# A change to a kernel

A Trainium2 kernel in raw Bass. Each change is traced through the code before it is run; then its result is given, and at the end why.

## The inputs

From the reference program:

~~~python
kernel_name = 'mk_recurrent_d2_jaxref_r8_415e50'
~~~

The reference program's inputs, by name, type and shape:

~~~text
L0_attn_x: float32 [8, 512, 128]
L0_attn_Wg: float32 [128, 128]
L0_attn_bg: float32 [128]
L0_attn_Wv: float32 [128, 128]
L0_attn_bv: float32 [128]
L0_attn_Wd: float32 [128, 128]
L0_attn_bd: float32 [128]
L0_ffn_macro_w: float32 [128, 4]
L0_ffn_micro_w: float32 [4, 128, 2]
L0_ffn_gate_w: float32 [8, 128, 256]
L0_ffn_up_w: float32 [8, 128, 256]
L0_ffn_down_w: float32 [8, 256, 128]
L1_attn_Wq: float32 [128, 128]
L1_attn_bq: float32 [128]
L1_attn_Wk: float32 [128, 128]
L1_attn_bk: float32 [128]
L1_attn_Wv: float32 [128, 128]
L1_attn_bv: float32 [128]
L1_attn_Wo: float32 [128, 128]
L1_attn_bo: float32 [128]
L1_ffn_gate_w: float32 [8, 128]
L1_ffn_w1: float32 [8, 128, 128]
L1_ffn_w2: float32 [8, 128, 128]
L1_ffn_w3: float32 [8, 128, 128]
L1_ffn_w1s: float32 [1, 128, 128]
L1_ffn_w2s: float32 [1, 128, 128]
L1_ffn_w3s: float32 [1, 128, 128]
~~~

## The kernel

This version passes the check below. Parts that the changes do not touch are left out, as marked.

~~~python
import math
from contextlib import ExitStack
import concourse.bass as bass
from concourse import mybir
ALU = mybir.AluOpType
ACT = mybir.ActivationFunctionType
AX_X = mybir.AxisListType.X
F32 = mybir.dt.float32
I32 = mybir.dt.int32
U32 = mybir.dt.uint32
F32R = mybir.dt.float32r
P = 128
SEQS = 8
TPS = 4
SEQ = TPS * P
TILES = SEQS * TPS
PARTS = 2
PSEQ = (3, 5)
PT = tuple(n * TPS for n in PSEQ)
P0 = (0, PT[0])
GROUPS = 4
EPG = 2
F0 = 256
FULL = PT[0] - GROUPS + 1
FT = TILES + GROUPS - 1
SORTED = FT
ROWS_AT = FULL
Y_FIRST = PT[0] + GROUPS
Y_TILES = (0, Y_FIRST, SORTED)
ZEROED = SORTED + SORTED % 2
STEPS = 11
ROW = P + EPG
HC = EPG * F0 // P
E1 = 8
TOPK1 = 2
PAIRS = E1 // 2
W13 = 2 * E1 * P
W13S = W13 + 2 * P
UNITS = E1 + 1
SLOTS = 2 * UNITS
GU0 = EPG * F0
D0 = HC * P
NR = GROUPS + GROUPS * EPG
T_GY = (21, 27)
# ... lines 45 to 50 stand in the diff
MASKED_AT = (1, 3, 5, 6)
FIRST_SCORES_AT = (5, 6, 7, 8)
FIRST_MASKED_AT = (6, 7, 8, 9)
RING = 3
LN_EPS = 1e-5
TOPK_EPS = 1e-9
ATT_EPS = 1e-6
MAGIC = float(1 << 23)
C_ID, C_LOWER, C_CAUSAL, C_ONES = (i * P for i in range(4))
C_FALL = C_CAUSAL + SEQ
C_TILE = C_FALL + E1
C_BEFORE = C_TILE + FT
CONSTS = C_BEFORE + E1 * E1
def gated_recurrent_moe_two_layers(
    nc, x, consts, router0, attn0_w, attn0_b, gate_up0, down0,
    attn1_w, attn1_b, wo1, bo1, w13, w2, out,
):
    ctx = ExitStack()
    with ctx:
        def sb(name, shape, dt=F32):
            return ctx.enter_context(nc.sbuf_tensor(name, shape, dt))
        def sem(name):
            return ctx.enter_context(nc.semaphore(name))
        sorted_rows = nc.dram_tensor("sorted_rows", [ZEROED * P, ROW], F32, kind="Internal").ap()
        sorted_y = nc.dram_tensor("sorted_y", [SORTED * P, P], F32, kind="Internal").ap()
        x_t = x.rearrange("b (t p) d -> b p t d", p=P)
        out_t = out.rearrange("b (t p) d -> b p t d", p=P)
        rows_t = sorted_rows.rearrange("(n p) c -> p n c", p=P)
        y_t = sorted_y.rearrange("(n p) c -> p n c", p=P)
        score_rows = nc.dram_tensor("score_rows", [2, TPS * E1, P], F32, kind="Internal").ap()
        ps = ctx.enter_context(nc.psum_tensor("ps", [P, 8, 512], F32))
        cst = sb("cst", [P, CONSTS])
        ident = cst[:, C_ID:C_ID + P]
# ... lines 84 to 88 left out
        a0b = sb("a0b", [P, 3])
        a0bh = sb("a0bh", [P, 3])
# ... lines 91 to 101 left out
        zero_rows = sb("zero_rows", [P, 2 * ROW])
# ... lines 103 to 105 left out
        sorted_sb = sb("sorted_sb", [P, ROWS_AT + TILES, ROW])
# ... lines 107 to 109 left out
        sT = sb("sT", [P, TILES, P])
# ... lines 111 to 191 left out
        td, scan, w13_round, of = in_one_place(
            [[("td", [P, 2, SEQ], F32), ("scan", [P, 2, SEQ], F32)]],
# ... lines 194 to 199 left out
        names = """dummy_set warm ident_in consts_in attn0_in attn1_in experts0_in down0_in experts1_in zeroed zero_tile pool_const
            chain vars rstd_at rstds normed_act normed_dve turned xnT_ready routed scored
            counted placed tot_out slots_ready group_ready bias0_ready bias1_ready
            rec_mm rec_act rec_keep rec_x rec_scan rec_turned rec_out fused fused_out
# ... lines 204 to 220 left out
        def normed_by(eng, q):
            if q in ON_DVE:
                eng.wait_ge(s["normed_dve"], ON_DVE.index(q) + 1)
            else:
                eng.wait_ge(s["normed_act"], q + 1 - sum(d < q for d in ON_DVE))
        def seq_of(tiles, q):
            return tiles[:, bass.ds(q * TPS, TPS), :]
# ... lines 228 to 231 left out
        def _(sp):
# ... lines 233 to 236 left out
            sp.dma_start(ident, consts[:, C_ID:C_ID + P]).then_inc(s["ident_in"], 16)
            sp.dma_start(r0[:, :], router0).then_inc(s["ident_in"], 16)
# ... lines 239 to 242 left out
            sp.dma_start(a0w[:, :], attn0_w).then_inc(s["attn0_in"], 16)
            sp.dma_start(a0b[:, :], attn0_b).then_inc(s["attn0_in"], 16)
# ... lines 245 to 247 left out
            sp.wait_ge(s["zero_tile"], 1)
            sp.dma_start(sorted_rows.rearrange("(p n r) c -> p n (r c)", p=P, r=2),
                         zero_rows[:, :].unsqueeze(1).broadcast_to([P, ZEROED // 2, 2 * ROW])).then_inc(s["zeroed"], 16)
# ... lines 251 to 297 left out
        def _(pool):
            pool.memset(minus_half[:, :], -0.5).then_inc(s["pool_const"], 1)
            pool.memset(zero_rows[:, :], 0.0).then_inc(s["zero_tile"], 1)
# ... lines 301 to 305 left out
            for q in range(SEQS):
# ... lines 307 to 310 left out
                pool.tensor_tensor(nmr[:, part], nmr[:, part], rstd[:, part], ALU.mult).then_inc(s["rstds"], 1)
# ... lines 312 to 334 left out
            def normalised(k):
# ... lines 336 to 339 left out
                for t in range(TPS):
                    last = pool.tensor_scalar(xn1[:, t, :], xa[:, TPS * k + t, :], mv1[:, t, 0:1], rstd1[:, t:t + 1],
                                              ALU.subtract, ALU.mult)
# ... lines 343 to 352 left out
            def hidden1(j, e):
                pool.wait_ge(s["m_sg"], UNITS * j + e + 1)
                pool.wait_ge(s["m_free"], SLOTS * j + 2 * e + 2)
                pool.tensor_tensor(gu[:, e % RING, 1, :], gu[:, e % RING, 0, :], gu[:, e % RING, 1, :],
                                   ALU.mult).then_inc(s["m_h"], 1)
            def result1(j):
                pool.wait_ge(s["m_of"], j + 1)
                pool.tensor_tensor(seq_of(xa, j), of[:, :].rearrange("p (t d) -> p t d", d=P), seq_of(xa, j),
                                   ALU.add).then_inc(s["m_xo"], 1)
            pool.wait_ge(s["rec_turned"], SEQS)
            pool.wait_ge(s["rec_scan"], SEQS)
# ... lines 364 to 393 left out
                if j < PSEQ[1]:
                    gather(PSEQ[0] + j, slice(2, 4))
                hidden1(j, 7)
                hidden1(j, 8)
        @block.scalar
        def _(act):
            act.wait_ge(s["dummy_set"], 1)
            nc.scalar.activation(dummy[:, 1:2], dummy[:, 0:1], ACT.Silu).then_inc(s["warm"], 1)
            def normalise(q):
                act.wait_ge(s["rstds"], q + 1)
                for t in range(TPS * q, TPS * (q + 1)):
                    last = nc.scalar.activation(rows[:, t, 0:P], xa[:, t, :], ACT.Identity, bias=nmr[:, t:t + 1],
                                                scale=rstd[:, t:t + 1])
                last.then_inc(s["normed_act"], 1)
            def xnT_out(q):
                act.wait_ge(s["turned"], q + 1)
                nc.scalar.copy(xnT[:, q * SEQ:(q + 1) * SEQ], ps[:, XN_BANKS[q], :]).then_inc(s["xnT_ready"], 1)
            def router_tanh(h):
                act.wait_ge(s["routed"], sum(PSEQ[:h + 1]))
                wait(act, "counted", h)
                nc.scalar.activation(th_r[:, 0:PT[h], :], ps[:, 7, 0:PT[h] * NR].rearrange("p (t r) -> p t r", r=NR),
                                     ACT.Tanh, scale=0.5).then_inc(s["scored"], 1)
            def rec_tanh(q):
                par = q % 2
                act.wait_ge(s["rec_mm"], q + 1)
                wait(act, "rec_scan", q - 1)
                nc.scalar.activation(td[:, par, :], ps[:, 3 * par + 2, :], ACT.Tanh, bias=a0bh[:, 2:3],
                                     scale=0.5).then_inc(s["rec_keep"], 1)
                nc.scalar.activation(tg[:, par, :], ps[:, 3 * par, :], ACT.Tanh, bias=a0bh[:, 0:1], scale=0.5)
                nc.scalar.activation(tv[:, par, :], ps[:, 3 * par + 1, :], ACT.Tanh,
                                     bias=a0b[:, 1:2]).then_inc(s["rec_act"], 1)
                act.wait_ge(s["rec_keep"], 2 * q + 1)
                nc.scalar.activation(td[:, par, :], td[:, par, :], ACT.Identity, bias=half[:, 0:1],
# ... lines 427 to 433 stand in the diff
            act.wait_ge(s["pool_const"], 5)
            normalise(0)
# ... lines 436 to 455 stand in the diff
            round_w0(1)
            rec_tanh(2)
            rec_out(0)
            round_w0(2)
            rec_tanh(3)
            rec_out(1)
            round_w0(3)
            for q in range(4, SEQS):
                rec_tanh(q)
                rec_out(q - 2)
            def sxT_out(n, par):
                act.wait_ge(s["f_turned"], n + 1)
                nc.scalar.copy(sx_round[:, par, :], ps[:, 7, 0:P]).then_inc(s["f_xT"], 1)
            def gate_silu(n, par):
                act.wait_ge(s["f_gate"], n + 1)
                wait(act, "f_h", n - 1)
                nc.scalar.activation(sg0[:, par, :], ps[:, par, :], ACT.Silu).then_inc(s["f_sg"], 1)
            def h0T_late(n):
                act.wait_ge(s["f_hT"], n + 1)
                nc.scalar.copy(h0T[:, n % 2, :], ps[:, 4, :]).then_inc(s["f_hTs"], 1)
            def result_late(n):
                act.wait_ge(s["f_down"], n + 1)
                nc.scalar.copy(sorted_sb[:, n, 0:P], ps[:, 6, 0:P]).then_inc(s["f_y"], 1)
            def late_slot(n):
                gate_silu(n, n % 2)
                if n + 1 < SORTED:
                    sxT_out(n + 1, 1 - n % 2)
                if n > 0:
                    h0T_late(n - 1)
                if n > 1:
                    result_late(n - 2)
            def gy_silu(k):
                act.wait_ge(gathered[k], 16 * TPS)
                wait(act, "c_var", k)
                nc.scalar.activation(gy[:, :].rearrange("p (t d) -> p t d", d=P), seq_of(ya, k), ACT.Silu).then_inc(s["c_gy"], 1)
            def xn1T_out(k, bank):
                act.wait_ge(s["c_turned"], k + 1)
                wait(act, "c_k", k)
                wait(act, "c_rest", k)
                nc.scalar.copy(xn1T[:, :], ps[:, bank, :]).then_inc(s["c_xT"], 1)
            def round_of(k):
                act.wait_ge(s["c_xT"], k + 1)
                wait(act, "m_gu", SLOTS * (k - 1))
                nc.scalar.copy(xc_round[k % 2][:, :], xn1T[:, :]).then_inc(s["c_round"], 1)
            def relu(k, i, bank):
                act.wait_ge(s[("c_q", "c_k")[i]], k + 1)
                wait(act, "c_qkT", 2 * k)
                nc.scalar.activation(relu_qk[:, i, :], ps[:, bank, :], ACT.Relu, bias=a1b[:, i:i + 1])
                nc.scalar.activation(exp_qk[:, i, :], ps[:, bank, :], ACT.Relu, bias=a1bn[:, i:i + 1],
                                     scale=-1.0).then_inc(s["c_relu"], 1)
            def softmax_exp(k):
                act.wait_ge(s["c_lgm"], k + 1)
                nc.scalar.activation(e1[:, :, :], lg[:, :, :], ACT.Exp).then_inc(s["c_exp"], 1)
            def feature_exp(k):
                act.wait_ge(s["c_relu"], 2 * (k + 1))
                nc.scalar.activation(exp_qk[:, :, :], exp_qk[:, :, :], ACT.Exp, scale=-1.0).then_inc(s["c_expq"], 1)
            def scoreT_out(k, bank):
                act.wait_ge(s["c_scoreT"], k + 1)
                wait(act, "score_stored", 16 * k)
                nc.scalar.copy(scoreT[:, :], ps[0:TPS * E1, bank, 0:P]).then_inc(s["c_scoreT_out"], 1)
            def unit_silu(j, e):
                if e == 0:
                    act.wait_ge(s["m_gu"], SLOTS * j + 1)
                    wait(act, "m_h", E1 * (j - 1) + 6)
                    nc.scalar.activation(gu[:, 0, 0, :], ps[:, BANKS[0], :], ACT.Silu).then_inc(s["m_sg"], 1)
                else:
                    act.wait_ge(s["m_free"], SLOTS * j + 2 * e + 1)
                    nc.scalar.activation(gu[:, e % RING, 0, :], gu[:, e % RING, 0, :], ACT.Silu).then_inc(s["m_sg"], 1)
            def final_silu(j):
# ... lines 525 to 537 stand in the diff
                    gy_silu(0)
                if n == T_GY[1]:
                    gy_silu(1)
                if n == T_TURN:
                    xn1T_out(0, 5)
                    round_of(0)
                if n == T_TURN + 3:
                    softmax_exp(0)
                if n == T_TURN + 4:
                    relu(0, 0, 5)
                if n == T_TURN + 6:
                    relu(0, 1, 5)
            h0T_late(SORTED - 1)
            result_late(SORTED - 2)
            result_late(SORTED - 1)
            feature_exp(0)
            act.wait_ge(s["f_h"], SORTED)
            for j in range(SEQS):
                k = j + 1
                for u in range(SLOTS):
                    if u == 0:
                        unit_silu(j, 0)
                    if u % 2 and u > 2:
                        unit_silu(j, u // 2)
                    if u == 4 and j > 0:
                        final_silu(j - 1)
                    if j == 0:
                        if u == 1:
                            xn1T_out(1, 2)
                        if u == 4:
                            relu(1, 0, 2)
                        if u == 5:
                            relu(1, 1, 5)
                        if u == 6:
                            softmax_exp(1)
                            feature_exp(1)
                        if u == 12:
                            scoreT_out(1, 4)
                    if u == 1 and 0 < j < SEQS - 1:
                        softmax_exp(k)
                        feature_exp(k)
                    if u == (1 if j == 0 else 5) and k < SEQS:
                        round_of(k)
                    if u == 6 and 0 < j < SEQS - 1:
                        scoreT_out(k, 2)
                    if k + 1 < SEQS:
                        if u == 3:
                            gy_silu(k + 1)
                        if u == 13:
                            xn1T_out(k + 1, 6)
                        if u == 15:
                            relu(k + 1, 0, 6)
                        if u == 16:
                            relu(k + 1, 1, 5)
            act.wait_ge(s["m_y"], UNITS * SEQS)
            act.wait_ge(s["m_gfT"], SEQS - 1)
            for i in range(2):
                c = slice(i * 2 * P, (i + 1) * 2 * P)
# ... lines 596 to 602 stand in the diff
                    pe.wait_ge(s["xnT_ready"], q if q > 3 else 1)
                for t in range(TPS):
                    last = pe.transpose(ps[:, XN_BANKS[q], t * P:(t + 1) * P], rows[:, TPS * q + t, 0:P], ident)
                last.then_inc(s["turned"], 1)
            def route(q):
                h = part_of(q)
                pe.wait_ge(s["xnT_ready"], q + 1)
                wait(pe, "tot_out", h)
                for t in range(TPS * q, TPS * (q + 1)):
                    c = (t - P0[h]) * NR
                    last = pe.matmul(ps[:, 7, c:c + NR], xnT[:, t * P:(t + 1) * P], r0[:, :], start=True, stop=True)
                last.then_inc(s["routed"], 1)
            def place(h):
                pe.wait_ge(s["counted"], h + 1)
                if h == 0:
                    pe.wait_ge(s["consts_in"], 16)
                pe.wait_ge(s["scored"], h + 1)
                pe.matmul(ps[:, 7, 0:GROUPS], lower, cum[:, :, PT[h] - 1], start=True, stop=True)
                pe.matmul(ps[:, 7, GROUPS:2 * GROUPS], ones, cum[:, :, PT[h] - 1], start=True, stop=True).then_inc(s["placed"], 1)
            def rec_project(q):
                par = q % 2
                wait(pe, "rec_act", q - 1)
                for i in (2, 0, 1):
                    last = pe.matmul(ps[:, 3 * par + i, :], a0w[:, i * P:(i + 1) * P],
                                     xnT[:, q * SEQ:(q + 1) * SEQ], start=True, stop=True)
                last.then_inc(s["rec_mm"], 1)
            def rec_turn(q):
# ... lines 630 to 636 stand in the diff
                pe.wait_ge(s["bias1_ready"], 1)
# ... lines 638 to 672 stand in the diff
            at_hand = [pe.alloc_register(f"at_hand{par}") for par in range(2)]
            behind = [pe.alloc_register(f"behind{par}") for par in range(2)]
            def group_of(reg):
                return pe.snap(reg, min_val=0, max_val=(GROUPS - 1) * D0)
            def in_parts(bank, par, c):
                pe.matmul(bank, sx_round[:, par, :], w0_round[:, c], start=True, stop=False)
                pe.matmul(bank, sx_rest[:, par, :], w0_round[:, c], start=False, stop=False)
                return pe.matmul(bank, sx_round[:, par, :], w0_rest[:, c], start=False, stop=True)
            def gate(n, par):
                g = group_of(at_hand[par])
                pe.wait_ge(s["f_xr"], n + 1)
                in_parts(ps[:, par, :], par, bass.ds(g * (2 * GU0 // D0), GU0)).then_inc(s["f_gate"], 1)
            def up(n, par):
                g = group_of(at_hand[par])
                in_parts(ps[:, 2 + par, :], par, bass.ds(g * (2 * GU0 // D0) + GU0, GU0)).then_inc(s["f_up"], 1)
            def down(n, par):
                g = group_of(behind[par])
                pe.wait_ge(s["f_hTs"], n + 1)
                wait(pe, "f_y", n)
                for c in range(HC):
                    last = pe.matmul(ps[:, 6, 0:P], h0T[:, par, c * P:(c + 1) * P],
                                     w0d[:, bass.ds(g + c * P, P)], start=(c == 0), stop=(c == HC - 1))
                last.then_inc(s["f_down"], 1)
            def turn_rows_late(n):
                pe.transpose(ps[:, 7, 0:P], sorted_sb[:, n, 0:P], ident).then_inc(s["f_turned"], 1)
            def turn_h0_late(n):
                pe.wait_ge(s["f_h"], n + 1)
                for c in range(HC):
                    last = pe.transpose(ps[:, 4, c * P:(c + 1) * P], h0[:, n % 2, c * P:(c + 1) * P], ident)
                last.then_inc(s["f_hT"], 1)
            def late_slot(n):
                par = n % 2
                gate(n, par)
# ... lines 706 to 715 left out
            def turn_xn1(k, bank):
                pe.wait_ge(s["c_xn"], k + 1)
                for t in range(TPS):
                    last = pe.transpose(ps[:, bank, t * P:(t + 1) * P], xn1[:, t, :], ident)
# ... lines 720 to 731 left out
            def turn_scores(k, bank):
                pe.wait_ge(s["c_scores"], k + 1)
                pe.transpose(ps[0:TPS * E1, bank, 0:P], score[:, :, :].rearrange("p e t -> p (e t)"),
                             ident).then_inc(s["c_scoreT"], 1)
# ... lines 736 to 743 left out
                        pe.wait_ge(s["c_scoreT_out"], j + 2)
                for c in range(TPS):
                    o = (c % 2) * (P + 1)
                    for sr in range(c + 1):
                        last = pe.matmul(ps[:, (2, 5)[c // 2], o:o + P + 1], at[:, sr, c * P:(c + 1) * P], vo[:, j % 2, sr, :],
                                         start=(sr == 0), stop=(sr == c))
                last.then_inc(s["c_num"], 1)
            def gate_up(j, u):
                e, part = divmod(u, 2)
                n = SLOTS * j + u
                if u == 0:
                    pe.wait_ge(s["c_rest"], j + 1)
                c = W13 + part * P if e == 0 else 4 * P * ((e - 1) // 2) + 2 * P * part + P * ((e - 1) % 2)
                c = slice(c, c + P)
                wait(pe, "m_free", n - RING + 1)
                bank = ps[:, BANKS[u % RING], :]
                par = j % 2
                pe.matmul(bank, w13_round[:, c], xc_round[par][:, :], start=True, stop=False)
                pe.matmul(bank, w13_round[:, c], xc_rest[par][:, :], start=False, stop=False)
                pe.matmul(bank, w13_rest[:, c], xc_round[par][:, :], start=False, stop=True).then_inc(s["m_gu"], 1)
            def unit_down(j, e):
                if e == 0:
                    wait(pe, "m_gf", j)
                    pe.wait_ge(s["m_free"], SLOTS * j + 2)
                else:
                    pe.wait_ge(s["m_h"], E1 * j + e)
                w = (e + E1) % UNITS
                pe.matmul(ps[:, 3, :], w2s[:, w * P:(w + 1) * P], gu[:, e % RING, 1, :],
                          start=(e == 0), stop=(e == E1)).then_inc(s["m_y"], 1)
            def turn_result(j, part=slice(0, TPS), bank=4):
                for t in range(part.start, part.stop):
                    last = pe.transpose(ps[:, bank, t * P:(t + 1) * P], gf[:, t * P:(t + 1) * P], ident)
                last.then_inc(s["m_gfT"], 1)
# ... lines 777 to 792 stand in the diff
                    pe.wait_ge(s["group_ready"], PARTS)
                    pe.wait_ge(sorted_in[1], 16)
# ... lines 795 to 800 stand in the diff
                    pe.wait_ge(s["c_round"], 1)
                    values(0, 0, 5)
                if n == T_TURN + 2:
                    pe.wait_ge(s["c_lg"], 1)
                    values(0, 1, 5)
                if n == T_TURN + 3:
                    pe.wait_ge(s["c_lg"], 2)
                    query(0, 5)
                if n == T_TURN + 5:
                    pe.wait_ge(s["c_relu"], 1)
                    key(0, 5)
                if n == T_TURN + 7:
                    pe.wait_ge(s["c_relu"], 2)
                    turn_scores(0, 5)
            down(SORTED - 2, SORTED % 2)
            turn_h0_late(SORTED - 1)
            down(SORTED - 1, 1 - SORTED % 2)
            pe.wait_ge(s["f_y"], SORTED)
            pe.wait_ge(s["w13_split"], 2 * (PAIRS + 1))
            for j in range(SEQS):
                k = j + 1
                for u in range(SLOTS):
                    gate_up(j, u)
                    if j > 0 and u in (1, 3):
                        unit_down(j - 1, E1 - 1 + u // 2)
                    if u >= 5 and u % 2:
                        unit_down(j, (u - 5) // 2)
                    if j == 0:
                        if u == 0:
                            turn_xn1(1, 2)
                        if u == 2:
                            values(1, 0, 5)
                            values(1, 1, 6)
# ... lines 834 to 883 left out
        def _(dve):
# ... lines 885 to 890 left out
            def stats(q):
                tiles = range(TPS * q, TPS * (q + 1))
                dve.wait_ge(x_in[q], 16)
                for t in tiles:
                    last = nc.vector.bn_stats(st[:, t, :], xa[:, t, :])
                link(last)
                for t in tiles:
                    last = nc.vector.bn_aggr(mv[:, t, :], st[:, t, :])
                link(last)
                nc.vector.tensor_scalar(nmr[:, tiles.start:tiles.stop], mv[:, tiles.start:tiles.stop, 0], -1.0, None, ALU.mult)
                nc.vector.tensor_scalar(var[:, tiles.start:tiles.stop], mv[:, tiles.start:tiles.stop, 1], LN_EPS, None,
                                        ALU.add).then_inc(s["vars"], 1)
            def groups(h):
# ... lines 904 to 907 left out
                link(nc.vector.tensor_scalar(sc, th_r[:, 0:n, :], 0.5, 0.5, ALU.mult, ALU.add))
                link(nc.vector.tensor_reduce(best[:, 0:n], macro, AX_X, ALU.max))
                link(nc.vector.tensor_tensor(oh, macro, best[:, 0:n].unsqueeze(2).broadcast_to(to_groups), ALU.is_ge))
                link(nc.vector.tensor_tensor(oh, oh, fall[:, E1 - GROUPS:E1].unsqueeze(1).broadcast_to(to_groups), ALU.mult))
                link(nc.vector.tensor_reduce(best_e[:, 0:n], oh, AX_X, ALU.max))
                link(nc.vector.tensor_tensor(oh, oh, best_e[:, 0:n].unsqueeze(2).broadcast_to(to_groups), ALU.is_equal))
                for g in range(GROUPS):
                    last = nc.vector.tensor_tensor_scan(cum[:, g, 0:n], ones[:, 0:n], ohg[:, 0:n, g], 0.0, ALU.mult, ALU.add)
                last.then_inc(s["counted"], 1)
            def usable(h):
# ... lines 918 to 925 left out
                link(nc.vector.tensor_tensor(mf, mf, b, ALU.mult))
            def weights_of_groups(h):
# ... lines 928 to 930 left out
                link(nc.vector.tensor_tensor(us, us, mfac[:, 0:n].unsqueeze(2).broadcast_to([P, n, GROUPS]), ALU.mult))
                link(nc.vector.tensor_tensor(us, us, ohg[:, 0:n, :], ALU.mult))
                link(nc.vector.tensor_tensor(uw[:, 0:n, :, :], micro,
                                             us.unsqueeze(3).broadcast_to([P, n, GROUPS, EPG]), ALU.mult))
                nc.vector.tensor_reduce(rows[:, P0[h]:P0[h] + n, P:ROW], uw[:, 0:n, :, :].rearrange("p t g e -> p t e g"),
# ... lines 936 to 943 left out
            def full_bases():
                link(nc.vector.tensor_scalar(ntile[:, :], total, 1.0 / P, (P / 2 - 0.5) / P, ALU.mult, ALU.subtract))
                link(nc.vector.tensor_scalar(ntile[:, :], ntile[:, :], MAGIC, MAGIC, ALU.add, ALU.subtract))
                link(nc.vector.tensor_tensor_scan(ends[:, :], ones[:, 0:GROUPS], ntile[:, :], 0.0, ALU.mult, ALU.add))
                nc.vector.tensor_scalar(limit[:, :], ends[:, :], float(P), None, ALU.mult)
                nc.vector.tensor_tensor(jump[:, :], group_no, ends[:, :], ALU.subtract)
                link(nc.vector.tensor_tensor(base[:, :], ends[:, :], ntile[:, :], ALU.subtract))
                nc.vector.tensor_scalar(jump[:, :], jump[:, :], full_tiles, float(P), ALU.add, ALU.mult)
                link(nc.vector.scalar_tensor_tensor(base[:, :], base[:, :], float(P), before, ALU.mult, ALU.add))
                link(nc.vector.tensor_scalar(base[:, :], base[:, :], 1.0, None, ALU.subtract))
            def left_over():
                link(nc.vector.scalar_tensor_tensor(left[:, :], ntile[:, :], -float(P), total, ALU.mult, ALU.add))
                nc.vector.tensor_scalar(limit[:, :], group_no, full_tiles, float(P), ALU.add, ALU.mult)
# ... lines 957 to 960 left out
            def last_bases():
                link(nc.vector.tensor_tensor(ntile[:, :], total, left[:, :], ALU.add))
                link(nc.vector.tensor_scalar(ntile[:, :], ntile[:, :], 1.0 / P, (P / 2 + 0.5) / P, ALU.mult, ALU.subtract))
                link(nc.vector.tensor_scalar(ntile[:, :], ntile[:, :], MAGIC, MAGIC, ALU.add, ALU.subtract))
                link(nc.vector.tensor_scalar(ntile[:, :], ntile[:, :], 0.0, None, ALU.max))
                link(nc.vector.tensor_tensor_scan(ends[:, :], ones[:, 0:GROUPS], ntile[:, :], 0.0, ALU.mult, ALU.add))
# ... lines 967 to 970 left out
                link(nc.vector.tensor_scalar(jump[:, :], jump[:, :], GROUPS - 1.0, float(P), ALU.add, ALU.mult))
                nc.vector.tensor_scalar(steps[:, 2 * GROUPS:STEPS], ends[:, 0:GROUPS - 1], steps[:, 2 * GROUPS - 1:2 * GROUPS],
                                        None, ALU.add)
            def slots(h):
# ... lines 975 to 979 left out
                link(nc.vector.tensor_tensor(b, b, jump[:, :].unsqueeze(2).broadcast_to(to), ALU.mult))
                link(nc.vector.tensor_tensor(w, w, b, ALU.add))
                link(nc.vector.tensor_tensor(w, w, ohg[:, 0:n, :].rearrange("p t g -> p g t"), ALU.mult))
                link(nc.vector.tensor_reduce(slot_f[:, 0:n], w.rearrange("p g t -> p t g"), AX_X, ALU.add))
                nc.vector.tensor_copy(slot[:, P0[h]:P0[h] + n], slot_f[:, 0:n]).then_inc(s["slots_ready"], 1)
            def groups_of_tiles(first, stop, bounds, weights):
                n = stop - first
                to = [1, n, bounds.shape[1]]
                p = past[0:1, 0:n, 0:bounds.shape[1]]
                link(nc.vector.tensor_tensor(p, cst[0:1, C_TILE + first:C_TILE + stop].unsqueeze(2).broadcast_to(to),
                                             bounds.unsqueeze(1).broadcast_to(to), ALU.is_ge))
                link(nc.vector.tensor_tensor(p, p, weights.unsqueeze(1).broadcast_to(to), ALU.mult))
                link(nc.vector.tensor_reduce(group_f[:, 0:n], p, AX_X, ALU.add))
                nc.vector.tensor_copy(group[:, first:stop], group_f[:, 0:n]).then_inc(s["group_ready"], 1)
            def rec_scan(q):
                par = q % 2
                dve.wait_ge(s["rec_act"], q + 1)
                nc.vector.scalar_tensor_tensor(tg[:, par, :], tg[:, par, :], 1.0, tv[:, par, :],
                                               ALU.add, ALU.mult).then_inc(s["rec_x"], 1)
                dve.wait_ge(s["rec_x"], q + 1)
                dve.wait_ge(s["rec_keep"], 2 * q + 2)
                wait(dve, "rec_turned", q - 1)
                nc.vector.tensor_tensor_scan(scan[:, par, :], td[:, par, :], tg[:, par, :], 0.0,
                                             ALU.mult, ALU.add).then_inc(s["rec_scan"], 1)
            def rest_of_w0(g):
                dve.wait_ge(s["w0_rounded"], g + 1)
                c = slice(2 * GU0 * g, 2 * GU0 * (g + 1))
                nc.vector.tensor_tensor(w0_rest[:, c], w0_raw[:, c], w0_round[:, c].bitcast(F32),
                                        ALU.subtract).then_inc(s["w0_split"], 1)
            def normalise(q):
                dve.wait_ge(s["rstds"], q + 1)
                for t in range(TPS * q, TPS * (q + 1)):
                    last = nc.vector.tensor_scalar(rows[:, t, 0:P], xa[:, t, :], rstd[:, t:t + 1], nmr[:, t:t + 1],
                                                   ALU.mult, ALU.add)
                last.then_inc(s["normed_dve"], 1)
            stats(0)
            stats(1)
# ... lines 1017 to 1035 stand in the diff
            left_over()
            dve.wait_ge(s["attn1_in"], 16 * 4)
            nc.vector.tensor_scalar(a1bn[:, :], a1b[:, 0:2], -1.0, None, ALU.mult)
            nc.vector.tensor_scalar(bv_cols[:, :], ones, a1b[:, 2:3], None, ALU.mult).then_inc(s["bias1_ready"], 1)
            rec_scan(0)
            groups(1)
            usable(1)
            weights_of_groups(1)
            rec_scan(1)
            counts(1)
# ... lines 1046 to 1056 stand in the diff
            def rest_of_rows(n, par):
                dve.wait_ge(s["f_xT"], n + 1)
                nc.vector.tensor_tensor(sx_rest[:, par, :], ps[:, 7, 0:P], sx_round[:, par, :].bitcast(F32),
                                        ALU.subtract).then_inc(s["f_xr"], 1)
            def hidden_late(n):
                par = n % 2
                dve.wait_ge(s["f_sg"], n + 1)
                wait(dve, "f_hT", n - 1)
                dve.wait_ge(s["f_up"], n + 1)
                for e in range(EPG):
                    c = slice(e * F0, (e + 1) * F0)
                    last = nc.vector.scalar_tensor_tensor(h0[:, par, c], sg0[:, par, c], sorted_sb[:, n, P + e:P + e + 1],
                                                          ps[:, 2 + par, c], ALU.mult, ALU.mult)
                last.then_inc(s["f_h"], 1)
            def late_slot(n):
                par = n % 2
                if n + 1 < SORTED:
                    rest_of_rows(n + 1, 1 - par)
                hidden_late(n)
            g3 = gy[:, :].rearrange("p (t d) -> p t d", d=P)
            def gated(k):
                dve.wait_ge(s["c_gy"], k + 1)
                link(nc.vector.tensor_tensor(g3, g3, seq_of(sT, k), ALU.mult))
            def added(k):
                link(nc.vector.scalar_tensor_tensor(seq_of(xa, k), g3, 0.5, seq_of(xa, k), ALU.mult, ALU.add))
            def stats1(k):
                for t in range(TPS):
                    last = nc.vector.bn_stats(st1[:, t, :], xa[:, TPS * k + t, :])
                link(last)
            def variances(k):
                wait(dve, "c_xn", k)
                for t in range(TPS):
                    last = nc.vector.bn_aggr(mv1[:, t, :], st1[:, t, :])
# ... lines 1090 to 1092 left out
                dve.wait_ge(s["c_v"], 2 * k + pair + 1)
                wait(dve, "c_num", k - 1)
                wait(dve, "c_exp", k)
                two = ps[:, bank, 0:2 * (P + E1)].rearrange("p (t c) -> p t c", c=P + E1)
                nc.vector.tensor_tensor(vo[:, k % 2, 2 * pair:2 * pair + 2, 0:P], two[:, :, 0:P],
                                        bv_wo[:, :].unsqueeze(1).broadcast_to([P, 2, P]), ALU.add)
                nc.vector.tensor_copy(lg[:, 2 * pair:2 * pair + 2, :], two[:, :, P:P + E1]).then_inc(s["c_lg"], 1)
            def below_max(k):
                dve.wait_ge(s["c_lg"], 2 * (k + 1))
                link(nc.vector.tensor_reduce(rm[:, :], lg[:, :, :], AX_X, ALU.max))
                nc.vector.tensor_tensor(lg[:, :, :], lg[:, :, :], rm[:, :].unsqueeze(2).broadcast_to([P, TPS, E1]),
                                        ALU.subtract).then_inc(s["c_lgm"], 1)
            def ranks(k):
                pairs = [P, TPS, E1, E1]
                dve.wait_ge(s["c_lgm"], k + 1)
                link(nc.vector.tensor_tensor(ahead[:, :, :, :], lg[:, :, :].unsqueeze(2).broadcast_to(pairs),
                                             lg[:, :, :].unsqueeze(3).broadcast_to(pairs), ALU.subtract))
                flat = ahead[:, :, :, :].rearrange("p t e o -> p t (e o)")
                before = cst[:, C_BEFORE:CONSTS].unsqueeze(1).broadcast_to([P, TPS, E1 * E1])
                link(nc.vector.tensor_tensor(flat, flat, before, ALU.is_gt))
                link(nc.vector.tensor_reduce(rank[:, :, :], ahead[:, :, :, :], AX_X, ALU.add))
            def scored(k):
                dve.wait_ge(s["c_exp"], k + 1)
                link(nc.vector.tensor_reduce(rs[:, :], e1[:, :, :], AX_X, ALU.add))
                link(nc.vector.reciprocal(rs[:, :], rs[:, :]))
                link(nc.vector.tensor_tensor(pr[:, :, :], e1[:, :, :], rs[:, :].unsqueeze(2).broadcast_to([P, TPS, E1]),
                                             ALU.mult))
                wait(dve, "c_scoreT", k)
                nc.vector.scalar_tensor_tensor(score[:, :, :].rearrange("p e t -> p t e"), rank[:, :, :], float(TOPK1),
                                               pr[:, :, :], ALU.is_lt, ALU.mult).then_inc(s["c_scores"], 1)
            dve.wait_ge(sorted_in[0], 16)
            rest_of_rows(0, 0)
            for n in range(SORTED):
# ... lines 1126 to 1131 stand in the diff
                        added(k)
                    if n == T_GY[k] + 1 + 3 * k:
                        stats1(k)
                    if n == T_GY[k] + 2 + 3 * k:
                        variances(k)
                if n == T_TURN + 1:
                    values_out(0, 0, 5)
                if n == T_TURN + 2:
                    values_out(0, 1, 5)
                    below_max(0)
                if n == T_TURN + 3:
                    ranks(0)
                if n == T_TURN + 5:
                    scored(0)
            def masked(j, sr):
                dve.wait_ge(s["c_a"], TPS * j + sr + 1)
                wait(dve, "c_num", j)
                w = SEQ - sr * P
                nc.vector.tensor_tensor(at[:, sr, sr * P:SEQ], ps[:, SCORE_BANKS[sr], 0:w], cst[:, C_CAUSAL:C_CAUSAL + w],
                                        ALU.mult).then_inc(s["c_at"], 1)
            def attention(j):
                dve.wait_ge(s["c_num"], j + 1)
                for i in range(2):
                    last = nc.vector.tensor_scalar(den[:, 2 * i:2 * i + 2],
                                                   ps[:, (2, 5)[i], 0:2 * (P + 1)].rearrange("p (t c) -> p t c", c=P + 1)[:, :, P],
                                                   ATT_EPS, None, ALU.add)
                link(last)
                link(nc.vector.reciprocal(den[:, :], den[:, :]))
            def attended(j, half):
                for c in (2 * half, 2 * half + 1):
                    o = (c % 2) * (P + 1)
                    last = nc.vector.scalar_tensor_tensor(s1[:, c, :], ps[:, (2, 5)[c // 2], o:o + P], den[:, c:c + 1], bo[:, :],
                                                          ALU.mult, ALU.add)
                if half:
                    last.then_inc(s["c_s1"], 1)
            def shared_hidden(j):
# ... lines 1168 to 1170 left out
                nc.vector.tensor_tensor(gu[:, 0, 1, :], gu[:, 0, 0, :], ps[:, BANKS[1], :], ALU.mult).then_inc(s["m_free"], 2)
            def scaled(j, u):
# ... lines 1173 to 1181 left out
                nc.vector.tensor_tensor(gu[:, e % RING, part, :], ps[:, BANKS[u % RING], :],
                                        spread[j % 2][(e - 1) // (E1 // 2)][:, c:c + SEQ], ALU.mult).then_inc(s["m_free"], 1)
            def final(j, i=None):
# ... lines 1185 to 1188 left out
                return nc.vector.tensor_tensor(of[:, c], ps[:, 6 if i else 4, c], s1[:, :, :].rearrange("p t d -> p (t d)")[:, c], ALU.mult)
# ... lines 1190 to 1290 left out
~~~

## The check

Each version is built for the chip and then run in the instruction-level simulator with its race detector on. The run must end, and the outputs must be finite and agree with the reference within bounds. A version can fail by a data race, a semaphore race, a deadlock, NaN or inf, wrong values, a read of memory that it has not written, or a refusal by the build. The simulator fills memory that was never written with NaN and refuses most reads of bytes that still belong to an earlier tile.

## Change 1, to the kernel above

~~~diff
--- before.py
+++ after.py
@@ -45,6 +45,10 @@
 T_TURN = 25
 XN_BANKS = (6, 5, 4) + (SEQS - 3) * (6,)
 ON_DVE = (1, 2)
+SCAN_AFTER = (0, 2)
+TURN_AFTER = (1, 3)
+WARM = 8
+REC_BANKS = (SEQS - 2) * (6,) + (5, 5)
 BANKS = (0, 1, 7)
 SCORE_BANKS = (6, 4, 4, 6)
 SCORES_AT = (0, 2, 4, 4)
@@ -427,7 +431,7 @@
                                      scale=0.499).then_inc(s["rec_keep"], 1)
             def rec_out(q):
                 act.wait_ge(s["rec_turned"], q + 1)
-                nc.scalar.copy(seq_of(sT, q), ps[:, 6, :].rearrange("p (t d) -> p t d", d=P)).then_inc(s["rec_out"], 1)
+                nc.scalar.copy(seq_of(sT, q), ps[:, REC_BANKS[q], :].rearrange("p (t d) -> p t d", d=P)).then_inc(s["rec_out"], 1)
             def round_w0(g):
                 c = slice(2 * GU0 * g, 2 * GU0 * (g + 1))
                 nc.scalar.copy(w0_round[:, c], w0_raw[:, c]).then_inc(s["w0_rounded"], 1)
@@ -436,20 +440,20 @@
             xnT_out(0)
             xnT_out(1)
             xnT_out(2)
+            router_tanh(0)
             normalise(3)
-            router_tanh(0)
             normalise(4)
+            xnT_out(3)
             act.wait_ge(s["bias0_ready"], 1)
             rec_tanh(0)
-            xnT_out(3)
             normalise(5)
             xnT_out(4)
             normalise(6)
             xnT_out(5)
             normalise(7)
             xnT_out(6)
+            rec_tanh(1)
             xnT_out(7)
-            rec_tanh(1)
             router_tanh(1)
             act.wait_ge(s["experts0_in"], 16)
             round_w0(0)
@@ -525,13 +529,13 @@
                 act.wait_ge(s["m_y"], UNITS * (j + 1))
                 wait(act, "m_gfT", j)
                 nc.scalar.activation(gf[:, :], ps[:, 3, :], ACT.Silu).then_inc(s["m_gf"], 1)
-            rec_out(SEQS - 2)
             sxT_out(0, 0)
-            rec_out(SEQS - 1)
             for n in range(SORTED):
                 late_slot(n)
                 if n == T_TURN + 8:
                     scoreT_out(0, 5)
+                if n in TURN_AFTER:
+                    rec_out(SEQS - 2 + TURN_AFTER.index(n))
                 if n == T_GY[0]:
                     act.wait_ge(s["bias1_ready"], 1)
                 if n == T_GY[0]:
@@ -596,7 +600,7 @@
                 nc.scalar.activation(gf[:, c], ps[:, 3, c], ACT.Silu).then_inc(s["m_gf"], 1)
         @block.tensor
         def _(pe):
-            pe.wait_ge(s["ident_in"], 32)
+            pe.wait_ge(s["zero_tile"], 1)
             def turn_xn(q):
                 normed_by(pe, q)
                 if q >= 3:
@@ -630,7 +634,7 @@
                 pe.wait_ge(s["rec_scan"], q + 1)
                 wait(pe, "rec_out", q)
                 for t in range(TPS):
-                    last = pe.transpose(ps[:, 6, t * P:(t + 1) * P], scan[:, q % 2, t * P:(t + 1) * P], ident)
+                    last = pe.transpose(ps[:, REC_BANKS[q], t * P:(t + 1) * P], scan[:, q % 2, t * P:(t + 1) * P], ident)
                 last.then_inc(s["rec_turned"], 1)
             def fuse_weights():
                 pe.wait_ge(s["attn1_in"], 16 * 4)
@@ -638,35 +642,38 @@
                 pe.wait_ge(s["tot_out"], PARTS)
                 pe.matmul(ps[:, 7, 0:P], a1w[:, 2 * P:3 * P], wo[:, :], start=True, stop=True)
                 pe.matmul(ps[:, 7, P:2 * P], bv_cols[:, :], wo[:, :], start=True, stop=True).then_inc(s["fused"], 1)
+            for i in range(WARM):
+                pe.matmul(ps[:, 0, 0:2 * ROW], zero_rows[:, 0:P], zero_rows[:, :], start=True, stop=True)
+            pe.wait_ge(s["ident_in"], 32)
             turn_xn(0)
             turn_xn(1)
             route(0)
             turn_xn(2)
             route(1)
             route(2)
-            turn_xn(3)
             pe.wait_ge(s["attn0_in"], 32)
             rec_project(0)
+            turn_xn(3)
             place(0)
             turn_xn(4)
             route(3)
             turn_xn(5)
+            rec_project(1)
             route(4)
             turn_xn(6)
             route(5)
             turn_xn(7)
             route(6)
-            rec_project(1)
             route(7)
             rec_project(2)
             rec_turn(0)
             place(1)
             rec_project(3)
             rec_turn(1)
-            for q in range(4, SEQS):
+            for q in range(3, SEQS):
                 rec_project(q)
                 rec_turn(q - 2)
-                if q == 5:
+                if q == 4:
                     fuse_weights()
             pe.wait_ge(s["w0_split"], GROUPS)
             pe.wait_ge(s["down0_in"], 16)
@@ -777,16 +784,14 @@
             pe.wait_ge(s["group_ready"], 1)
             pe.reg_load(at_hand[0], group[0:1, 0:1])
             pe.wait_ge(s["fused_out"], 1)
-            rec_turn(SEQS - 2)
             pe.wait_ge(sorted_in[0], 16)
             turn_rows_late(0)
             pe.wait_ge(s["rec_act"], SEQS)
             gate(0, 0)
-            rec_turn(SEQS - 1)
             up(0, 0)
             pe.reg_mov(behind[0], at_hand[0])
             pe.reg_load(at_hand[1], group[0:1, 1:2])
-            pe.wait_ge(s["rec_out"], SEQS)
+            pe.wait_ge(s["rec_out"], SEQS - 2)
             turn_rows_late(1)
             for n in range(1, SORTED):
                 if n == FULL - 1:
@@ -795,6 +800,8 @@
                 if n == T_TURN:
                     pe.wait_ge(s["experts1_in"], 16 * 3)
                 late_slot(n)
+                if n in TURN_AFTER:
+                    rec_turn(SEQS - 2 + TURN_AFTER.index(n))
                 if n == T_TURN:
                     turn_xn1(0, 5)
                 if n == T_TURN + 1:
@@ -1017,19 +1024,19 @@
             stats(2)
             normalise(1)
             normalise(2)
+            dve.wait_ge(s["attn0_in"], 32)
+            nc.vector.tensor_scalar(a0bh[:, :], a0b[:, :], 0.5, None, ALU.mult).then_inc(s["bias0_ready"], 1)
             stats(3)
             stats(4)
-            dve.wait_ge(s["attn0_in"], 32)
-            nc.vector.tensor_scalar(a0bh[:, :], a0b[:, :], 0.5, None, ALU.mult).then_inc(s["bias0_ready"], 1)
-            stats(5)
-            stats(6)
             dve.wait_ge(s["consts_in"], 16)
             groups(0)
-            stats(7)
+            stats(5)
             usable(0)
+            stats(6)
             counts(0)
             full_bases()
             weights_of_groups(0)
+            stats(7)
             slots(0)
             dve.wait_ge(s["pool_const"], 5)
             groups_of_tiles(0, FULL, ends[0:1, 0:GROUPS - 1], step_by[:, 0:GROUPS - 1])
@@ -1046,11 +1053,11 @@
             last_bases()
             slots(1)
             groups_of_tiles(FULL, SORTED, steps[0:1, :], step_by[:, :])
-            for q in range(2, SEQS):
+            for q in range(2, SEQS - 2):
                 rec_scan(q)
                 if q - 2 < GROUPS:
                     rest_of_w0(q - 2)
-                if q == SEQS - 3:
+                if q == SEQS - 4:
                     dve.wait_ge(s["fused"], 1)
                     nc.vector.tensor_copy(vg_w[:, 0:P], ps[:, 7, 0:P])
                     nc.vector.tensor_copy(bv_wo[:, :], ps[:, 7, P:2 * P]).then_inc(s["fused_out"], 1)
@@ -1126,6 +1133,8 @@
                 if n == FULL:
                     dve.wait_ge(sorted_in[1], 16)
                 late_slot(n)
+                if n in SCAN_AFTER:
+                    rec_scan(SEQS - 2 + SCAN_AFTER.index(n))
                 for k in range(2):
                     if n == T_GY[k] + 1:
                         gated(k)
~~~

### Trace

1. The diff, in order.
 - Constants: SCAN_AFTER, TURN_AFTER, WARM, and REC_BANKS = (6,6,6,6,6,6,5,5).
 - ACT rec_out reads bank REC_BANKS[q].
 - ACT start: router_tanh(0), xnT_out(3) and rec_tanh(1) move earlier.
 - ACT late loop: rec_out(6) and rec_out(7) move to n=1 and n=3.
 - PE: the first wait becomes zero_tile. Eight warm matmuls go to bank 0, columns 0:260, then the ident_in wait.
 - PE rec_turn writes REC_BANKS[q].
 - PE start: turn_xn(3) moves after rec_project(0), and rec_project(1) moves after turn_xn(5). The loop becomes range(3, SEQS), with fuse_weights at q==4.
 - PE late: rec_turn(6) and rec_turn(7) move to n=1 and n=3, and the rec_out wait becomes 6.
 - DVE start: bias0 and the stats move. The rec_scan loop stops at 5, the fused copy moves to q==4, and rec_scan(6) and rec_scan(7) come after n=0 and n=2.

2. Warm matmuls. Is zero_rows written? `pool.memset(zero_rows[:, :], 0.0).then_inc(s["zero_tile"], 1)` precedes `pe.wait_ge(s["zero_tile"], 1)`. Shape: lhsT is [128,128], rhs is [128,260] and the output is 260 fp32 columns, within the 512 of one bank. Bank 0 is next written by rec_project(0) on the same queue; the Trainium skill states that matmuls start and complete in program order. ACT reads bank 0 only after rec_mm 1. Closed.

3. ACT/PE/DVE start order: can it deadlock? router_tanh(0) needs routed 3. That comes from route(2), which needs xnT_ready 3, and xnT_out(0..2) precede router_tanh(0). turn_xn(3) needs normed_act 2, given by normalise(0) and normalise(3); normalise(3) needs stats(3), which is ahead of groups(0). place(0) needs counted 1 and scored 1, both available. turn_xn(4) needs normed_act 3 and xnT_ready 4: xnT_out(3) follows normalise(4) and needs turned 4. turn_xn(5) needs xnT_ready 5 and normalise(5), hence stats(5), now after groups(0), whose scored input is already produced. stats(6) precedes counts(0). stats(7) follows counts(0), which uses placed from place(0), earlier on PE. No cycle is visible.

4. Banks for rec_project(1): banks 3, 4 and 5, where XN_BANKS put q=1 in 5 and q=2 in 4. route(2) waits xnT_ready 3 before it, so both have been evacuated. rec_tanh(1), moved before xnT_out(7), needs rec_mm 2, already issued after turn_xn(5). rec_turn(0) writes bank 6 after route(7), which waits xnT_ready 8. Closed.

5. The PE loop by hand. The printed lines after route(7) run: rec_project(2), rec_turn(0), place(1), rec_project(3), rec_turn(1). The lines `rec_project(3)` and `rec_turn(1)` remain as context. The loop now starts at 3, so its first trip is rec_project(3), rec_turn(1). Is this a second issue of both? The hunk header gives 35 old and 38 new lines: the three warm/ident lines account for the difference, so nothing removed the earlier pair. Both calls are issued twice.

6. What the first rec_project(3) does: `wait(pe, "rec_act", q - 1)` asks for rec_act 2. It writes banks 3, 4, 5 and raises rec_mm to 4. ACT rec_tanh(3) waits `rec_mm` 4 and then reads banks 5, 3 and 4. The second rec_project(3) again asks only for rec_act 2, a value reached when rec_tanh(1) finished, and writes banks 3, 4, 5 once more. Is there any wait between the second write and rec_tanh(3)'s reads? Between them on PE stands rec_turn(1), with rec_scan 2 and rec_out 1. rec_scan(1) follows rec_tanh(1); rec_out(0) precedes rec_tanh(3) on ACT. Neither tells that rec_tanh(3) has read, which rec_act 4 would. In the other direction, rec_mm 4 is met by the first copy, so ACT does not wait for the second. The accesses are unordered, on the same bank and all quadrants. The Trainium skill states that a TensorE write with a ScalarE access to one bank and quadrant at once raises PSUM_COLLISION.

7. The second rec_turn(1): `wait(pe, "rec_out", q)` asks rec_out 1, met by rec_out(0). It rewrites bank 6, while rec_out(1) waits rec_turned 2, met by the first copy, and reads bank 6. This pair is also unordered. From here rec_turned runs one ahead.

8. A middle trip, q=4. rec_mm is 5 after the duplicate, before rec_project(4). rec_tanh(4) needs rec_mm 5, so it may read banks 0..2 while rec_project(4) writes them, or before it does, with stale sequence 2 data. The values would be wrong besides. On the last trip rec_mm ends at 9; no waiter falls short, so no deadlock follows. All rec_mm increments come from the one in-order PE queue, so they are not ambiguous increments.

9. Remaining places. fuse_weights at q==4 waits attn1_in and tot_out 2; DVE takes fused at q==4, and rec_scan(4) needs only rec_tanh(4) and rec_turned 3, so no cycle. The late rec_turn(6) writes bank 5 after `rec_act` SEQS, so rec_tanh's readers of bank 5 are done; turn_xn1 takes bank 5 only at n=25. rec_out 6 orders bank 6 before down. The memory shared by td/scan with w13_round is written in lines left out, so the effect of the later scans there cannot be settled.

10. Weighing: the duplicated rec_project(3) and rec_turn(1) leave PE writes of banks 3 to 6 unordered with ACT reads, on every schedule as far as semaphores go. This precedes any comparison of outputs, so wrong values rank behind it. The forecast is a data race on PSUM, around rec_tanh(3) or rec_out(1).

Verdict before the run: it fails with a data race (chance of passing: 3 in 100).

### Result

The version failed with a data race.

~~~text
PsumBankConflict: PSUM bank conflict (core 0): Activation READ(ps) and the earlier PE WRITE(ps) both use PSUM bank 5, partitions 0-31, and nothing orders them: the earlier instruction is PE instruction #97 and engine Activation is only synchronized with PE instructions through #92.
Prior Instruction I-1713 :  PE Matmult wait:S[rec_act]>=2 out=[dt.float32@ps_set+2560:[[4096, 128], [1, 512]]] in=[dt.float32@xnT_set+1536:[[4096, 128], [1, 512]], dt.float32@a0w_set+256:[[384, 128], [1, 128]]] start_tensor_calc=True stop_tensor_calc=True tile_size=(128, 128) tile_position=(0, 0) 
Current Instruction I-845 : ACT Activation wait:S[rec_scan]>=2 out=[dt.float32@td_set+512:[[1024, 128], [1, 512]]] in=[dt.float32@ps_set+2560:[[4096, 128], [1, 512]], dt.float32@a0bh_set+2:[[3, 128], [1, 1]], 0.5, 0] func=ActivationFunctionType.Tanh  update:S[rec_keep]++1
~~~

## Trying a fix

Steps 5 and 6 found it. PE #97 is the repeated `rec_project(3)`'s first matmul (`rec_act` >= 2, offset 2560, bank 5). Four `rec_turn(1)` transposes separate it from #92, the first copy's last matmul; `rec_mm` 4 orders the tanh only through #92.

~~~diff
--- before.py
+++ after.py
@@ -671,5 +671,5 @@
             rec_project(3)
             rec_turn(1)
-            for q in range(3, SEQS):
+            for q in range(4, SEQS):
                 rec_project(q)
                 rec_turn(q - 2)
~~~

Starting the loop at 4 issues each projection and turn once, so `rec_mm` and `rec_turned` match their sequence numbers again and the second turn of step 7 goes too. The fusion stays at q == 4, and sequences 6 and 7 keep their late places. The remaining risk is a fault hidden behind this one: likely the memory shared with `w13_round`, or left-out waits in the late loop. The printed bank waits otherwise hold. Chance of passing: 88 in 100.

The patched version passed the check.

The run confirms that starting the loop at 4 removes the reported conflict and shows no second fault; it was not run on a chip. The patch cures the fault: `rec_project(3)` and `rec_turn(1)` are issued once each. It gives up only the new loop start; `fuse_weights()` at q == 4 and the late turns and scans stay. Deleting the two calls in front of the loop instead would issue the same instructions in the same order.

## Why change 1 failed

The rule is that accesses of different engines to one PSUM bank and quadrant must be ordered; it stands in the message and in the Trainium skill's PSUM page. Before the change each projection was issued once: `rec_mm` ordered the tanh reads after it, and the next writer of the same banks waited for `rec_act` q - 1. That page says a real overlap raises `PSUM_COLLISION` with mostly wrong read data, so the tanh could read wrong data on a chip too (not run).

The trace in hindsight. The forecast before the run was right. Step 5 decided it, counting that nothing removed the earlier pair; step 6 gave the mechanism. Both hold.

Step 7's second pair, the repeated `rec_turn(1)` against `rec_out(1)` on bank 6, is not named by the message; the patched version lacks the repeat. The same holds for step 8's early `rec_mm`.

Step 9 left open the memory that `td` and `scan` share in lines left out. The patched version keeps the late scans, so the simulator accepts them; this settles nothing about a chip.

To carry over. When a change widens a loop's range over iterations that were peeled off before it, check that the peeled calls were removed: a repeated producer raises its count early and reuses a wait that is already met.
